# A change to a kernel

A Trainium2 kernel in raw Bass. Each change is traced through the code before it is run; then its result is given, and at the end why.

## The inputs

From the reference program:

~~~python
kernel_name = 'mk_flamingo_gated_d1_seqx_r4_20d72e'
~~~

The reference program's inputs, by name, type and shape:

~~~text
x: float32 [8, 512, 256]
ctx_1024: float32 [8, 64, 256]
mask_Bx1xSxS2_if1: int32 [8, 1, 512, 64]
g_xattn: float32 [1]
g_ffn: float32 [1]
L0_xattn_Wq: float32 [256, 256]
L0_xattn_bq: float32 [256]
L0_xattn_Wo: float32 [256, 256]
L0_xattn_bo: float32 [256]
L0_ffn_kernel: bfloat16 [256, 256]
L0_ffn_input_scale: float32 [1]
L0_ffn_kernel_scale: float32 [1]
L0_ffn_bias: bfloat16 [256]
~~~

## The kernel

This version passes the check below. Parts that the changes do not touch are left out, as marked.

~~~python
from contextlib import ExitStack
import numpy as np
import concourse.bass as bass
from concourse import mybir
ALU = mybir.AluOpType
ACT = mybir.ActivationFunctionType
AX_X = mybir.AxisListType.X
F32 = mybir.dt.float32
F32R = mybir.dt.float32r
BF16 = mybir.dt.bfloat16
FP8 = mybir.dt.float8e4
I32 = mybir.dt.int32
P = 128
MASKED = -(2.0 ** 100)
EPS = 1e-5
FP8_MAX = 240.0
# ... lines 17 to 20 left out
    ident = np.eye(P, dtype=np.float32)
    own_head = (row[:, None] // DK == np.arange(P // DK)[None, :]).astype(np.float32)
    own_half = ((np.arange(D)[None, :] // DK) % 2 == row[:, None] // KEYS).astype(np.float32)
    den = np.zeros((P, 2, 2, 2, 8), np.float32)
# ... lines 25 to 37 left out
def build(nc, x, mask, mask_t, ctx_t, ctx_v, wq_t, bq_col, bq_row, wo_t, bo_row, gates, w_ffn, s_in, s_k, bias_row,
          const_f32, const_b16, out):
    B, S, D = x.shape
    KEYS = mask.shape[2]
    H = 16
    DK = D // H
    TILES = S // P
    HALVES = D // P
    HPH = P // DK
    GROUPS = 4
    SHIFT_ROWS = KEYS + 2 * H
    PAIR = 2 * DK
    STACK = 3 * PAIR
    PAIRS_PER_HALF = P // PAIR
    BO_ROWS = 96
    STAGED = 16 * 3 * PAIRS_PER_HALF
    assert (S, D, KEYS, DK, HALVES) == (512, 256, 64, 16, 2) and B % 2 == 0
    with ExitStack() as ctx:
        def sb(name, shape, dt=F32):
            return ctx.enter_context(nc.sbuf_tensor(name, shape, dt))
        def sem(name):
            return ctx.enter_context(nc.semaphore(name))
        cf = sb("cf", [P, P + HPH + D + 64 + 2])
        ident = cf[:, 0:P]
# ... lines 62 to 65 left out
        cb = sb("cb", [P, P + 8 * P + P], BF16)
        ident_b = cb[:, 0:P]
        shift_w = cb[:, P:9 * P].rearrange("p (g c) -> p g c", g=8)
        ones_b = cb[:, 9 * P:10 * P]
        wq = sb("wq", [P, HALVES, D])
        wq_hi = sb("wq_hi", [P, HALVES, D], F32R)
        wq_lo = sb("wq_lo", [P, HALVES, D], F32R)
        wo = sb("wo", [P, HALVES, D])
        wo_hi = sb("wo_hi", [P, HALVES, D], F32R)
        wo_lo = sb("wo_lo", [P, HALVES, D], F32R)
        bq = sb("bq", [P, HALVES])
        bq_line = sb("bq_line", [1, D])
        ones_line = sb("ones_line", [1, P])
        bo_rest = sb("bo_rest", [BO_ROWS, D])
        bo_part = [sb(f"bo_part{n}", [BO_ROWS, D], BF16) for n in range(2)]
        bo_rows = sb("bo_rows", [BO_ROWS, D], BF16)
# ... lines 82 to 88 stand in the diff
        wf_q = sb("wf_q", [P, HALVES, D], BF16)
        bias_b = sb("bias_b", [P, D], BF16)
        ctxT = sb("ctxT", [P, HALVES, B * KEYS])
        kT = sb("kT", [P, HALVES, B * KEYS])
        kT_hi = sb("kT_hi", [P, HALVES, B * KEYS], F32R)
        kT_lo = sb("kT_lo", [P, HALVES, B * KEYS], F32R)
        k_stack = sb("k_stack", [STACK, HALVES, PAIRS_PER_HALF, B * KEYS], F32R)
        minus_half = sb("minus_half", [P, TILES])
        x_all = sb("x_all", [P, B, TILES, D])
        mask_i = [sb(f"mask_i{p}", [P, TILES, KEYS], I32) for p in range(2)]
        mask_ti = [sb(f"mask_ti{p}", [KEYS, S], I32) for p in range(2)]
        ctx2 = [sb(f"ctx2{p}", [P, HALVES, P]) for p in range(2)]
        stats = sb("stats", [P, TILES, 6])
        mv = sb("mv", [P, TILES, 2])
        vare = sb("vare", [P, TILES])
        rstd = sb("rstd", [P, TILES])
# ... lines 105 to 120 left out
        pv = [sb(f"pv{p}", [P, HALVES, S]) for p in range(2)]
        den = sb("den", [P, S])
        rden = sb("rden", [P, TILES * H])
        rden_x = sb("rden_x", [P, TILES, HALVES, P])
        att = sb("att", [P, HALVES, S])
        att_hi = sb("att_hi", [P, HALVES, S], F32R)
        att_lo = sb("att_lo", [P, HALVES, S], F32R)
        wf_f, wf_c = (att[:, m].rearrange("p (k d) -> p k d", k=HALVES) for m in range(2))
        wf_e = pv[1][:, 0].rearrange("p (k d) -> p k d", k=HALVES)
        stats2 = sb("stats2", [P, TILES, 6])
        mv2 = sb("mv2", [P, TILES, 2])
        vare2 = sb("vare2", [P, TILES])
        rstd2 = sb("rstd2", [P, TILES])
        u = sb("u", [P, TILES, D], BF16)
        u8 = sb("u8", [P, HALVES, S], FP8)
        y = sb("y", [P, TILES, D], BF16)
        yb = sb("yb", [P, TILES, D], BF16)
        score = [ctx.enter_context(nc.psum_tensor(f"score{s}", [P, 2 * S], F32)) for s in range(2)]
        pv_ps = ctx.enter_context(nc.psum_tensor("pv_ps", [P, S], F32))
        den_ps = ctx.enter_context(nc.psum_tensor("den_ps", [P, S], F32))
        front_ps = ctx.enter_context(nc.psum_tensor("front_ps", [P, S], F32))
# ... lines 142 to 147 stand in the diff
        x_rest_loaded = sem("x_rest_loaded")
        m_loaded = [sem(f"m_loaded{p}") for p in range(2)]
        wqhi_ready = sem("wqhi_ready")
        wqlo_ready = sem("wqlo_ready")
        wohi_ready = sem("wohi_ready")
        wolo_ready = sem("wolo_ready")
        tanh_ready = sem("tanh_ready")
# ... lines 155 to 157 left out
        scales_ready = sem("scales_ready")
        wfq_ready = sem("wfq_ready")
        wf_step = sem("wf_step")
        kt_done = sem("kt_done")
        kt_ready = sem("kt_ready")
        kthi_ready = sem("kthi_ready")
        ktlo_ready = sem("ktlo_ready")
        k_staged = sem("k_staged")
# ... lines 166 to 191 left out
        shift_ready = sem("shift_ready")
        b_done = sem("b_done")
        exp_done = sem("exp_done")
        pv_done = sem("pv_done")
        pv_copied = sem("pv_copied")
        den_copied = sem("den_copied")
        dent_done = sem("dent_done")
        rden_ready = sem("rden_ready")
        rdenx_ready = sem("rdenx_ready")
        rdent_done = sem("rdent_done")
        att_ready = sem("att_ready")
        atthi_ready = sem("atthi_ready")
        attlo_ready = sem("attlo_ready")
        wo_done = sem("wo_done")
        x1_ready = sem("x1_ready")
        stats2_done = sem("stats2_done")
        mv2_done = sem("mv2_done")
        vare2_done = sem("vare2_done")
        rstd2_done = sem("rstd2_done")
        u_ready = sem("u_ready")
        ut_done = sem("ut_done")
        u8_ready = sem("u8_ready")
        y_done = sem("y_done")
        y_ready = sem("y_ready")
# ... lines 216 to 222 stand in the diff
                eng.wait_ge(s, n)
        def wait_all(eng, first, *rest):
            rest = [(s, n) for s, n in rest if not (isinstance(n, int) and n <= 0)]
            for _, n in rest:
                if not isinstance(n, int):
# ... lines 228 to 231 left out
        def all_iterations(eng, iteration):
            def plain(i):
                iteration(i, i % 2, ahead=i + 2 < B, front=0 <= i + 1 < B, current=0 <= i < B, rear=0 <= i - 1 < B,
                          tail=i - 2 >= 0)
            for i in range(-2, 2):
                plain(i)
# ... lines 238 to 244 stand in the diff
        block = ctx.enter_context(nc.Block())
        @block.sync
        def _(sp):
            def batch_loads(b, p):
# ... lines 249 to 256 stand in the diff
            def stack_q(f):
                wait(sp, b_done, 4 * f)
                wait(sp, qhi_ready, 2 * f + 2)
                wait(sp, qlo_ready, 2 * f + 2)
                stack(q_stack, (q_hi, q_lo, q_hi), q_staged)
            def next_loads(b, k, p):
                wait_all(sp, (c_loaded, 16 * C_LOADS), (m_loaded[p], 48 * k), (mb_ready, b - 1), (mt_ready, b - 1),
# ... lines 264 to 288 stand in the diff
                if load:
                    next_loads(i + 3, half + 1, h)
            iteration(-1, 0, 0, load=True)
            iteration(0, 0, 1, load=True)
            with sp.Fori(0, (B - 4) // 2) as k:
                for h in range(2):
# ... lines 295 to 300 stand in the diff
            pool.memset(ones_line[:], 1.0)
            pool.memset(bo_rows[:], 0.0).then_inc(half_ready, 1)
            pool.wait_ge(half_ready, 1)
            def mask_bias(f, p):
                wait_all(pool, (half_ready, 1), (m_loaded[p], masks_of(f, p)),
                         (a_done, 4 * f))
                pool.tensor_scalar(mbias[:], mask_i[p][:], 0.0, MASKED, ALU.is_equal, ALU.mult).then_inc(mb_ready, 1)
            def mask_bias_by_key(e, p):
                wait_all(pool, (half_ready, 1), (m_loaded[p], masks_of(e, p)),
                         (b_done, 4 * e - 4))
                pool.tensor_scalar(shift[p][0:KEYS, :], mask_ti[p][:], 0.0, MASKED, ALU.is_equal,
                                   ALU.mult).then_inc(mt_ready, 1)
            def inverse_deviation(b, agg, first, result, first_done, result_done, agg_done, free):
                wait_all(pool, (half_ready, 1), (agg_done, b + 1),
                         (free, b))
                pool.tensor_scalar(first[:], agg[:, :, 1], EPS, None, ALU.add).then_inc(first_done, 1)
                wait(pool, first_done, b + 1)
                pool.tensor_tensor(result[:], first[:], minus_half[:], ALU.pow).then_inc(result_done, 1)
            def block_keys(f):
# ... lines 320 to 327 left out
                ins.then_inc(khi_ready, 1)
            def q_low(f, m):
                wait(pool, qhi_ready, 2 * f + m + 1)
                wait(pool, q_staged, STAGED * f)
                pool.tensor_tensor(q_lo[:, m], qf[:, m], q_hi[:, m].bitcast(F32), ALU.subtract).then_inc(qlo_ready, 1)
            def att_low(r, m):
                wait(pool, atthi_ready, 2 * r + m + 1)
                pool.tensor_tensor(att_lo[:, m], att[:, m], att_hi[:, m].bitcast(F32), ALU.subtract).then_inc(attlo_ready, 1)
            def split_bo():
                pool.wait_ge(w_loaded, 16 * W_LOADS)
                for n in range(2):
                    pool.tensor_copy(bo_part[n][:], bo_rest[:]).then_inc(bo_step, 1)
                    pool.wait_ge(bo_step, 2 * n + 1)
                    pool.tensor_tensor(bo_rest[:], bo_rest[:], bo_part[n][:], ALU.subtract).then_inc(bo_step, 1)
                    pool.wait_ge(bo_step, 2 * n + 2)
                for n, part in enumerate((bo_part[0], bo_part[1], bo_rest)):
# ... lines 344 to 350 stand in the diff
                    inverse_deviation(t, mv2, vare2, rstd2, vare2_done, rstd2_done, mv2_done, u_ready)
# ... lines 352 to 357 stand in the diff
                    q_low(f, 0)
                    q_low(f, 1)
                if ahead:
                    mask_bias_by_key(e, pc)
# ... lines 362 to 376 stand in the diff
                wait(act, zt_done, 2 * f + m + 1)
                wait(act, q_done, 2 * f)
                nc.scalar.activation(z_hi[:, m], front_ps[:, :], ACT.Copy).then_inc(zhi_ready, 1)
            def q_high(f, m):
# ... lines 381 to 383 left out
                nc.scalar.activation(q_hi[:, m], qf[:, m], ACT.Copy).then_inc(qhi_ready, 1)
            def exp(c, g):
                wait(act, b_done, 4 * c + g + 1)
                wait(act, pv_done, 4 * c + g - 3)
                nc.scalar.activation(probs[:, 2 * g:2 * g + 2], score[g % 2][:, :].rearrange("p (a s) -> p a s", a=2),
                                     ACT.Exp, scale=float(DK) ** -0.5).then_inc(exp_done, 1)
            def key_pairs(f, p):
                if isinstance(f, int) and f == 0:
                    act.wait_ge(k_staged, STAGED)
# ... lines 393 to 399 left out
            def den_copy(c):
                wait(act, pv_done, 4 * c + 4)
                wait(act, dent_done, c)
                nc.scalar.activation(den[:], den_ps[:, :], ACT.Copy).then_inc(den_copied, 1)
            def spread_reciprocals(r):
                wait(act, rden_ready, r + 1)
                nc.scalar.activation(rden_x[:].rearrange("p t m (h e) -> p (t m h) e", e=DK),
                                     rden[:].unsqueeze(2).broadcast_to((P, TILES * H, DK)),
                                     ACT.Copy).then_inc(rdenx_ready, 1)
            def u_quantise(t):
                wait_all(act, (scales_ready, 1), (ut_done, t + 1))
                nc.scalar.activation(u8[:], rear_b.rearrange("p (m s) -> p m s", m=HALVES), ACT.Copy,
                                     scale=sc[:, 3:4], saturate=False).then_inc(u8_ready, 1)
            def shift_copy(f, p):
                wait(act, nmt_done, f + 1)
                wait(act, b_done, 4 * f - 4)
                nc.scalar.activation(shift[p][KEYS:SHIFT_ROWS, :], front_b[KEYS:SHIFT_ROWS, 0:S],
                                     ACT.Copy).then_inc(shift_ready, 1)
            def pv_copy(c, p, m):
                wait(act, pv_done, 4 * c + 2 * m + 2)
                wait(act, att_ready, 2 * c - 2)
                nc.scalar.activation(pv[p][:, m], pv_ps[:, :], ACT.Copy).then_inc(pv_copied, 1)
# ... lines 422 to 439 stand in the diff
                    exp(c, 0)
                    exp(c, 1)
                if front:
                    z_high(f, 1)
                if rear:
                    spread_reciprocals(r)
                if current:
                    exp(c, 2)
                if tail:
                    u_quantise(t)
# ... lines 450 to 453 left out
                if tail:
                    y_scale(t, 0)
# ... lines 456 to 459 left out
                if tail:
                    y_scale(t, 1)
                if front:
                    key_pairs(f, pf)
# ... lines 464 to 466 left out
                if rear:
                    att_high(r, 0)
                    att_high(r, 1)
                if front:
# ... lines 471 to 480 stand in the diff
                dve.wait_ge(wqhi_ready, 1)
                nc.vector.tensor_tensor(wq_lo[:], wq[:], wq_hi[:].bitcast(F32), ALU.subtract).then_inc(wqlo_ready, 1)
                for m in range(HALVES):
                    dve.wait_ge(kt_done, m + 1)
                    nc.vector.tensor_scalar(kT[:, m], score[0][:, m * S:(m + 1) * S], bq[:, m:m + 1], None,
                                            ALU.add).then_inc(kt_ready, 1)
# ... lines 487 to 523 stand in the diff
                    ins = nc.vector.bn_stats(st[:, n], x_all[:, bass.ds(b, 1), n].rearrange("p a d -> p (a d)"))
                ins.then_inc(first_done, 1)
                wait_all(dve, (x_loaded[0], 16), (first_done, b + 1))
                for n in range(TILES):
                    ins = nc.vector.bn_aggr(agg[:, n], st[:, n])
                ins.then_inc(second_done, 1)
            def first_stats(e):
                if isinstance(e, int) and e < 2:
                    dve.wait_ge(x_loaded[e], 16)
                else:
                    dve.wait_ge(x_rest_loaded, 16)
                layer_norm_stats(e, stats, mv, stats_done, mv_done)
            def first_norm(e):
                wait(dve, rstd_done, e + 1)
                wait(dve, zt_done, 2 * e)
                for n in range(TILES):
                    ins = nc.vector.tensor_scalar(z[:, n], x_all[:, bass.ds(e, 1), n].rearrange("p a d -> p (a d)"),
                                                  mv[:, n, 0:1], rstd[:, n:n + 1], ALU.subtract, ALU.mult)
                ins.then_inc(z_ready, 1)
# ... lines 543 to 551 left out
            def q_float(f, m):
# ... lines 553 to 555 left out
                nc.vector.scalar_tensor_tensor(qf[:, m], front_ps[:, :], bq[:, m:m + 1], flag[:], ALU.add,
                                               ALU.mult).then_inc(qf_ready, 1)
            def block_values(f, p):
                wait(dve, v_done, f + 1)
                wait(dve, pv_done, 4 * f - 4)
                nc.vector.tensor_tensor(v_blk[p][:], front_ps[:, 0:D], own_half, ALU.mult).then_inc(vblk_ready, 1)
            def row_max(f, n):
                wait(dve, a_done, 4 * f + n + 1)
                nc.vector.tensor_reduce(negmax[:, n], score[n % 2][:, :].rearrange("p (h j) -> p h j", h=H), AX_X,
                                        ALU.max, negate=True).then_inc(max_done, 1)
            def split_max(f):
                wait(dve, max_done, 4 * f + 4)
                wait(dve, nmt_done, f)
                nc.vector.tensor_copy(negmax_b[:, :, 0], negmax[:]).then_inc(nmhi_ready, 1)
# ... lines 570 to 590 stand in the diff
                for n in range(TILES):
                    ins = nc.vector.tensor_scalar(u[:, n], x_all[:, bass.ds(t, 1), n].rearrange("p a d -> p (a d)"),
                                                  mv2[:, n, 0:1], rstd2[:, n:n + 1], ALU.subtract, ALU.mult)
                ins.then_inc(u_ready, 1)
            def add_bias(t, h):
                wait(dve, y_ready, 2 * t + h + 1)
                nc.vector.tensor_tensor(yb[:, 2 * h:2 * h + 2], y[:, 2 * h:2 * h + 2],
                                        bias_b[:].unsqueeze(1).broadcast_to((P, 2, D)), ALU.add).then_inc(yb_ready, 1)
            def output(t, h):
                wait(dve, yb_ready, 2 * t + h + 1)
                xb = x_all[:, bass.ds(t, 1), 2 * h:2 * h + 2].rearrange("p a t d -> p (a t d)")
                nc.vector.scalar_tensor_tensor(xb, yb[:, 2 * h:2 * h + 2].rearrange("p t d -> p (t d)"), tgate[:, 1:2],
                                               xb, ALU.mult, ALU.add).then_inc(out_ready, 1)
# ... lines 604 to 632 stand in the diff
                if front:
                    block_values(f, pf)
                if tail:
# ... lines 636 to 643 stand in the diff
                if ahead:
                    unmasked_flag(e)
# ... lines 646 to 677 stand in the diff
                    wait(pe, shift_ready, f)
                else:
                    wait(pe, zlo_ready, 2 * f + 1)
                for t in range(TILES):
                    ins = nc.tensor.transpose(front_ps[:, t * P:(t + 1) * P], z[:, t, m * P:(m + 1) * P], ident)
                ins.then_inc(zt_done, 1)
            def q_project(f, m):
# ... lines 685 to 687 left out
                if isinstance(f, int) and f == 0 and m == 0:
                    pe.wait_ge(wqlo_ready, 1)
                steps = [(a, b, k) for k in range(HALVES) for a, b in ((wq_hi, z_hi), (wq_lo, z_hi), (wq_hi, z_lo))]
                for n, (a, b, k) in enumerate(steps):
                    ins = mm(front_ps[:, :], a[:, k, m * P:(m + 1) * P], b[:, k], start=(n == 0),
                             stop=(n == len(steps) - 1))
                ins.then_inc(q_done, 1)
# ... lines 695 to 744 left out
            def weigh_values(c, p, g):
# ... lines 746 to 756 left out
                for n in range(2):
# ... lines 758 to 760 left out
                    ins = mm(den_ps[32 * jd:32 * jd + 32, :], den_w[:, m], probs[:, pair], start=(m == 0), stop=(m == 1))
                ins.then_inc(pv_done, 1)
            def den_transpose(r):
                wait(pe, den_copied, r + 1)
                wait(pe, x1_ready, 2 * r)
                for t in range(TILES):
                    ins = nc.tensor.transpose(rear_ps[:, t * P:(t + 1) * P], den[:, t * P:(t + 1) * P], ident)
                ins.then_inc(dent_done, 1)
            def rden_transpose(r, m):
                wait(pe, rdenx_ready, r + 1)
                if m == 0:
                    wait(pe, y_ready, 2 * r)
                if m == 1:
                    wait(pe, att_ready, 2 * r + 1)
# ... lines 775 to 789 stand in the diff
                        mm(dst, a[:, m, t * P:(t + 1) * P], w[:, m], start=(n == 0), stop=False)
                    ins = mm(dst, ones_b[0:BO_ROWS], bo_rows[:], start=False, stop=True)
                ins.then_inc(wo_done, 1)
            def u_transpose(r, rear):
                wait(pe, u_ready, r + 1)
                if rear:
                    wait(pe, rden_ready, r + 2)
                else:
                    wait(pe, x1_ready, 2 * r + 2)
                for m in range(HALVES):
                    for t in range(TILES):
                        ins = nc.tensor.transpose(rear_b[:, m * S + t * P:m * S + (t + 1) * P],
                                                  u[:, t, m * P:(m + 1) * P], ident_b)
                ins.then_inc(ut_done, 1)
            def ffn(r, h):
                if h == 0:
                    wait_all(pe, (wfq_ready, 1), (u8_ready, r + 1))
                else:
                    wait_all(pe, (wfq_ready, 1), (y_ready, 2 * r + 1))
                for t in (2 * h, 2 * h + 1):
                    for m in range(HALVES):
                        ins = mm(rear_ps[:, (t % 2) * D:(t % 2 + 1) * D], u8[:, m, t * P:(t + 1) * P], wf_q[:, m],
                                 start=(m == 0), stop=(m == HALVES - 1))
                ins.then_inc(y_done, 1)
            def iteration(i, pc, ahead, front, current, rear, tail):
# ... lines 815 to 853 left out
                if front:
                    scores_by_query(f, pf, 0)
                    scores_by_query(f, pf, 1)
                if ahead:
                    count_masked(e, pc)
                if front:
                    scores_by_query(f, pf, 2)
                if rear:
                    out_project(r, 0)
                if front:
                    scores_by_query(f, pf, 3)
                if rear:
                    out_project(r, 1)
# ... lines 867 to 872 stand in the diff
    import numpy as _np
    import concourse.bacc as _bacc
    from concourse import mybir as _mybir
# ... lines 876 to 911 left out
~~~

## The check

Each version is built for the chip and then run in the instruction-level simulator with its race detector on. The run must end, and the outputs must be finite and agree with the reference within bounds. A version can fail by a data race, a semaphore race, a deadlock, NaN or inf, wrong values, a read of memory that it has not written, or a refusal by the build. The simulator fills memory that was never written with NaN and refuses most reads of bytes that still belong to an earlier tile.

## Change 1, to the kernel above

~~~diff
--- before.py
+++ after.py
@@ -82,7 +82,7 @@
         gate = sb("gate", [P, 2])
         tgate = sb("tgate", [P, 2])
         scale_in = sb("scale_in", [P, 2])
-        sc = sb("sc", [P, 8])
+        sc = sb("sc", [P, 9])
         wf = sb("wf", [P, HALVES, D], BF16)
         wf_8 = sb("wf_8", [P, HALVES, D], FP8)
         wf_8h = sb("wf_8h", [P, HALVES, D], FP8)
@@ -142,6 +142,10 @@
         rear_ps = ctx.enter_context(nc.psum_tensor("rear_ps", [P, S], F32))
         front_b = front_ps[:, :].bitcast(BF16)
         rear_b = rear_ps[:, :].bitcast(BF16)
+        last_den, last_rden, last_wo = front_ps[:, :], (score[0][:, 0:S], score[0][:, S:2 * S]), (score[1][:, 0:S], score[1][:, S:2 * S])
+        last_u, last_y = (pv_ps[:, :].bitcast(BF16), rear_b), (den_ps[:, :], front_ps[:, :])
+        wq_loaded = sem("wq_loaded")
+        ctx_loaded = sem("ctx_loaded")
         c_loaded = sem("c_loaded")
         w_loaded = sem("w_loaded")
         x_loaded = [sem(f"x_loaded{b}") for b in range(2)]
@@ -216,7 +220,7 @@
         yb_ready = sem("yb_ready")
         out_ready = sem("out_ready")
         stored = sem("stored")
-        C_LOADS = 6
+        C_LOADS = 4
         W_LOADS = 7
         def wait(eng, s, n):
             if not (isinstance(n, int) and n <= 0):
@@ -238,7 +242,7 @@
             with eng.Fori(0, (B - 4) // 2) as k:
                 for h in range(2):
                     iteration(2 * k + (2 + h), h, ahead=True, front=True, current=True, rear=True, tail=True)
-            for i in range(B - 2, B + 2):
+            for i in range(B - 2, B):
                 plain(i)
         def masks_of(b, p):
             return 48 * ((b - p) // 2 + 1) if isinstance(b, int) else 24 * (b - p) + 48
@@ -249,8 +253,10 @@
                 sp.dma_start(mask_i[p][:], mask[b].rearrange("a (t p) j -> p (a t) j", p=P)).then_inc(m_loaded[p], 16)
                 sp.dma_start(mask_ti[p][:], mask_t[b].rearrange("a j s -> j (a s)")).then_inc(m_loaded[p], 16)
                 sp.dma_start(ctx2[p][:], ctx_v[b].rearrange("a (k p) n -> p (a k) n", p=P)).then_inc(m_loaded[p], 16)
-            def stack(dst, parts, staged):
+            def stack(dst, parts, staged, ready=(None, None, None)):
                 for n, part in enumerate(parts):
+                    if ready[n] is not None:
+                        sp.wait_ge(ready[n], 1)
                     for j in range(PAIRS_PER_HALF):
                         sp.dma_start(dst[PAIR * n:PAIR * (n + 1), :, j].bitcast(F32),
                                      part[PAIR * j:PAIR * (j + 1)].bitcast(F32)).then_inc(staged, 16)
@@ -264,25 +270,23 @@
                          (v_done, b - 1))
                 batch_loads(bass.ds(b, 1), p)
             sp.dma_start(x_all[:, 0], x[0].rearrange("(t p) d -> p t d", p=P)).then_inc(x_loaded[0], 16)
-            sp.dma_start(wq[:], wq_t.rearrange("(k p) n -> p k n", p=P)).then_inc(c_loaded, 16)
-            sp.dma_start(ctxT[:], ctx_t.rearrange("(k p) n -> p k n", p=P)).then_inc(c_loaded, 16)
+            sp.dma_start(wq[:], wq_t.rearrange("(k p) n -> p k n", p=P)).then_inc(wq_loaded, 16)
+            sp.dma_start(ctxT[:], ctx_t.rearrange("(k p) n -> p k n", p=P)).then_inc(ctx_loaded, 16)
+            sp.dma_start(cf[:], const_f32).then_inc(c_loaded, 16)
+            sp.dma_start(bq[:], bq_col).then_inc(c_loaded, 16)
+            sp.dma_start(cb[:], const_b16).then_inc(c_loaded, 16)
+            sp.dma_start(bq_line[:], bq_row).then_inc(c_loaded, 16)
             batch_loads(bass.ds(0, 1), 0)
-            sp.dma_start(cf[:], const_f32).then_inc(c_loaded, 16)
-            sp.dma_start(cb[:], const_b16).then_inc(c_loaded, 16)
-            sp.dma_start(bq[:], bq_col).then_inc(c_loaded, 16)
-            sp.dma_start(bq_line[:], bq_row).then_inc(c_loaded, 16)
             sp.dma_start(gate[:], gates.broadcast_to((P, 2))).then_inc(w_loaded, 16)
             sp.dma_start(bo_rest[:], bo_row.broadcast_to((BO_ROWS, D))).then_inc(w_loaded, 16)
             sp.dma_start(wo[:], wo_t.rearrange("(k p) n -> p k n", p=P)).then_inc(w_loaded, 16)
+            sp.dma_start(x_all[:, 1], x[1].rearrange("(t p) d -> p t d", p=P)).then_inc(x_loaded[1], 16)
+            batch_loads(bass.ds(1, 1), 1)
             sp.dma_start(wf[:], w_ffn.rearrange("(k p) n -> p k n", p=P)).then_inc(w_loaded, 16)
             sp.dma_start(scale_in[:, 0:1], s_in.broadcast_to((P, 1))).then_inc(w_loaded, 16)
             sp.dma_start(scale_in[:, 1:2], s_k.broadcast_to((P, 1))).then_inc(w_loaded, 16)
             sp.dma_start(bias_b[:], bias_row.broadcast_to((P, D))).then_inc(w_loaded, 16)
-            sp.dma_start(x_all[:, 1], x[1].rearrange("(t p) d -> p t d", p=P)).then_inc(x_loaded[1], 16)
-            batch_loads(bass.ds(1, 1), 1)
-            sp.wait_ge(kthi_ready, 1)
-            sp.wait_ge(ktlo_ready, 1)
-            stack(k_stack, (kT_hi, kT_hi, kT_lo), k_staged)
+            stack(k_stack, (kT_hi, kT_hi, kT_lo), k_staged, (kthi_ready, None, ktlo_ready))
             sp.dma_start(x_all[:, 2:B], x[2:B].rearrange("b (t p) d -> p b t d", p=P)).then_inc(x_rest_loaded, 16)
             def iteration(i, half, h, load):
                 stack_q(i + 1)
@@ -295,6 +299,13 @@
                     iteration(2 * k + (1 + h), k + 1, h, load=True)
             for i in range(B - 3, B - 1):
                 iteration(i, None, None, load=False)
+            sp.wait_ge(out_ready, 2 * B - 2)
+            sp.dma_start(out[B - 2].rearrange("(t p) d -> p t d", p=P), x_all[:, B - 2]).then_inc(stored, 16)
+            for h in range(2):
+                sp.wait_ge(out_ready, 2 * B - 1 + h)
+                sp.dma_start(out[B - 1, 2 * h * P:2 * (h + 1) * P].rearrange("(t p) d -> p t d", p=P),
+                             x_all[:, B - 1, 2 * h:2 * h + 2]).then_inc(stored, 16)
+            sp.wait_ge(stored, 16 * (B + 1))
         @block.gpsimd
         def _(pool):
             pool.memset(minus_half[:], -0.5)
@@ -344,7 +355,10 @@
                     pool.tensor_copy(bo_rows[32 * n:32 * n + 1], part[32 * n:32 * n + 1]).then_inc(bo_ready, 1)
                     pool.wait_ge(bo_ready, n + 1)
             def iteration(i, pc, ahead, front, current, rear, tail):
+                is_first = isinstance(i, int) and i == -2
                 is_second = isinstance(i, int) and i == -1
+                is_third = isinstance(i, int) and i == 0
+                later = ahead and not (isinstance(i, int) and i == -2)
                 f, r, e, t = i + 1, i - 1, i + 2, i - 2
                 pf = 1 - pc
                 if tail:
@@ -352,6 +366,8 @@
                 if front:
                     block_keys(f)
                     mask_bias(f, pf)
+                if is_second:
+                    split_bo()
                 if ahead:
                     inverse_deviation(e, mv, vare, rstd, vare_done, rstd_done, mv_done, z_ready)
                 if front:
@@ -362,15 +378,19 @@
                 if rear:
                     att_low(r, 0)
                     att_low(r, 1)
-                if is_second:
-                    split_bo()
             all_iterations(pool, iteration)
+            inverse_deviation(B - 2, mv2, vare2, rstd2, vare2_done, rstd2_done, mv2_done, u_ready)
+            for h in range(2):
+                half = slice(2 * h, 2 * h + 2)
+                pool.wait_ge(mv2_done, B + h)
+                pool.wait_ge(u_ready, B - 1)
+                pool.tensor_scalar(vare2[:, half], mv2[:, half, 1], EPS, None, ALU.add).then_inc(vare2_done, 1)
+                pool.wait_ge(vare2_done, B + h)
+                pool.tensor_tensor(rstd2[:, half], vare2[:, half], minus_half[:, half], ALU.pow).then_inc(rstd2_done, 1)
         @block.scalar
         def _(act):
-            act.wait_ge(c_loaded, 16 * C_LOADS)
+            act.wait_ge(wq_loaded, 16)
             nc.scalar.activation(wq_hi[:], wq[:], ACT.Copy).then_inc(wqhi_ready, 1)
-            act.wait_ge(w_loaded, 16 * W_LOADS)
-            nc.scalar.activation(tgate[:], gate[:], ACT.Tanh).then_inc(tanh_ready, 1)
             act.wait_ge(kt_ready, 2)
             nc.scalar.activation(kT_hi[:], kT[:], ACT.Copy).then_inc(kthi_ready, 1)
             def z_high(f, m):
@@ -422,18 +442,25 @@
             def att_high(r, m):
                 wait(act, att_ready, 2 * r + m + 1)
                 nc.scalar.activation(att_hi[:, m], att[:, m], ACT.Copy).then_inc(atthi_ready, 1)
+            def store(t):
+                wait(act, out_ready, 2 * t + 2)
+                act.dma_start(out[bass.ds(t, 1)].rearrange("a (n p) d -> p a n d", p=P),
+                              x_all[:, bass.ds(t, 1)]).then_inc(stored, 16)
             def y_scale(t, h):
                 wait(act, y_done, 2 * t + h + 1)
                 nc.scalar.activation(y[:, 2 * h:2 * h + 2], rear_ps[:, :].rearrange("p (a d) -> p a d", a=2), ACT.Copy,
                                      scale=sc[:, 4:5]).then_inc(y_ready, 1)
-            def store(t):
-                wait(act, out_ready, 2 * t + 2)
-                act.dma_start(out[bass.ds(t, 1)].rearrange("a (n p) d -> p a n d", p=P),
-                              x_all[:, bass.ds(t, 1)]).then_inc(stored, 16)
             def iteration(i, pc, ahead, front, current, rear, tail):
+                is_first = isinstance(i, int) and i == -2
                 is_second = isinstance(i, int) and i == -1
+                is_third = isinstance(i, int) and i == 0
+                later = ahead and not (isinstance(i, int) and i == -2)
                 c, f, r, t = i, i + 1, i - 1, i - 2
                 pf = 1 - pc
+                if is_second:
+                    act.wait_ge(w_loaded, 16 * W_LOADS)
+                    nc.scalar.activation(tgate[:], gate[:], ACT.Tanh).then_inc(tanh_ready, 1)
+                    nc.scalar.activation(wo_hi[:], wo[:], ACT.Copy).then_inc(wohi_ready, 1)
                 if front:
                     z_high(f, 0)
                 if current:
@@ -471,10 +498,21 @@
                     shift_copy(f, pf)
                 if tail:
                     store(t)
-                if is_second:
-                    nc.scalar.activation(wo_hi[:], wo[:], ACT.Copy).then_inc(wohi_ready, 1)
             all_iterations(act, iteration)
-            act.wait_ge(stored, 16 * B)
+            spread_reciprocals(B - 1)
+            u_quantise(B - 2)
+            att_high(B - 1, 0)
+            y_scale(B - 2, 0)
+            att_high(B - 1, 1)
+            y_scale(B - 2, 1)
+            for h in range(2):
+                act.wait_ge(ut_done, B + h)
+                nc.scalar.activation(u8[:, :, 2 * h * P:2 * (h + 1) * P],
+                                     last_u[h].rearrange("p (m s) -> p m s", m=HALVES)[:, :, 2 * h * P:2 * (h + 1) * P],
+                                     ACT.Copy, scale=sc[:, 3:4], saturate=False).then_inc(u8_ready, 1)
+                act.wait_ge(y_done, 2 * B - 1 + h)
+                nc.scalar.activation(y[:, 2 * h:2 * h + 2], last_y[h].rearrange("p (a d) -> p a d", a=2), ACT.Copy,
+                                     scale=sc[:, 4:5]).then_inc(y_ready, 1)
         @block.vector
         def _(dve):
             def split_projection():
@@ -487,37 +525,37 @@
             def split_keys():
                 dve.wait_ge(kthi_ready, 1)
                 nc.vector.tensor_tensor(kT_lo[:], kT[:], kT_hi[:].bitcast(F32), ALU.subtract).then_inc(ktlo_ready, 1)
-            def prepare_rear():
+            def prepare_scales():
                 dve.wait_ge(tanh_ready, 1)
                 dve.wait_ge(wohi_ready, 1)
                 nc.vector.tensor_tensor(wo_lo[:], wo[:], wo_hi[:].bitcast(F32), ALU.subtract).then_inc(wolo_ready, 1)
                 nc.vector.reciprocal(sc[:, 0:2], scale_in[:]).then_inc(wf_step, 1)
                 dve.wait_ge(wf_step, 1)
                 nc.vector.tensor_scalar(sc[:, 5:6], sc[:, 0:1], sc[:, 0:1], None, ALU.mult).then_inc(wf_step, 1)
-                nc.vector.tensor_scalar(wf_f, wf[:], sc[:, 1:2], None, ALU.mult).then_inc(wf_step, 1)
+                nc.vector.tensor_scalar(sc[:, 8:9], scale_in[:, 0:1], scale_in[:, 1:2], None, ALU.mult)
                 dve.wait_ge(wf_step, 2)
                 nc.vector.tensor_scalar(sc[:, 2:3], sc[:, 5:6], FP8_MAX ** 2 / D, None, ALU.is_gt).then_inc(wf_step, 1)
+                dve.wait_ge(wf_step, 3)
+                nc.vector.tensor_scalar(sc[:, 6:7], sc[:, 2:3], -0.5, 1.0, ALU.mult, ALU.add)
+                nc.vector.tensor_scalar(sc[:, 7:8], sc[:, 2:3], 1.0, None, ALU.add).then_inc(wf_step, 1)
                 dve.wait_ge(wf_step, 4)
+                nc.vector.tensor_scalar(sc[:, 3:4], sc[:, 0:1], sc[:, 6:7], None, ALU.mult)
+                nc.vector.tensor_scalar(sc[:, 4:5], sc[:, 8:9], sc[:, 7:8], None, ALU.mult).then_inc(scales_ready, 1)
+            def prepare_ffn():
+                nc.vector.tensor_scalar(wf_f, wf[:], sc[:, 1:2], None, ALU.mult).then_inc(wf_step, 1)
+                dve.wait_ge(wf_step, 5)
                 nc.vector.tensor_scalar(wf_c, wf_f, FP8_MAX, -FP8_MAX, ALU.min, ALU.max)
-                nc.vector.tensor_scalar(sc[:, 6:7], sc[:, 2:3], -0.5, 1.0, ALU.mult, ALU.add)
-                nc.vector.tensor_scalar(sc[:, 7:8], sc[:, 2:3], 1.0, None, ALU.add)
-                nc.vector.tensor_scalar(sc[:, 5:6], scale_in[:, 0:1], scale_in[:, 1:2], None,
-                                        ALU.mult).then_inc(wf_step, 1)
-                dve.wait_ge(wf_step, 5)
-                nc.vector.tensor_scalar(sc[:, 3:4], sc[:, 0:1], sc[:, 6:7], None, ALU.mult)
-                nc.vector.tensor_scalar(sc[:, 4:5], sc[:, 5:6], sc[:, 7:8], None, ALU.mult).then_inc(scales_ready, 1)
-                nc.vector.tensor_copy(wf_8[:], wf_c, saturate=False)
                 nc.vector.tensor_scalar(wf_8h[:], wf_f, 0.5, None, ALU.mult, saturate=False).then_inc(wf_step, 1)
                 dve.wait_ge(wf_step, 6)
-                nc.vector.tensor_scalar(wf_f, wf_8h[:], 2.0, None, ALU.mult)
-                nc.vector.tensor_scalar(wf_c, wf_8h[:], FP8_MAX / 2, -FP8_MAX / 2, ALU.min,
-                                        ALU.max).then_inc(wf_step, 1)
+                nc.vector.tensor_copy(wf_8[:], wf_c, saturate=False)
+                nc.vector.tensor_scalar(wf_f, wf_8h[:], 2.0, None, ALU.mult).then_inc(wf_step, 1)
                 dve.wait_ge(wf_step, 7)
-                nc.vector.scalar_tensor_tensor(wf_e.rearrange("p a b -> p (a b)"),
-                                               wf_c.rearrange("p a b -> p (a b)"), -2.0,
-                                               wf_f.rearrange("p a b -> p (a b)"), ALU.mult,
+                nc.vector.tensor_scalar(wf_c, wf_8h[:], FP8_MAX / 2, -FP8_MAX / 2, ALU.min, ALU.max).then_inc(wf_step, 1)
+                dve.wait_ge(wf_step, 8)
+                nc.vector.scalar_tensor_tensor(wf_e.rearrange("p a b -> p (a b)"), wf_c.rearrange("p a b -> p (a b)"),
+                                               -2.0, wf_f.rearrange("p a b -> p (a b)"), ALU.mult,
                                                ALU.add).then_inc(wf_step, 1)
-                dve.wait_ge(wf_step, 8)
+                dve.wait_ge(wf_step, 9)
                 nc.vector.tensor_tensor(wf_q[:], wf_8[:], wf_e, ALU.add).then_inc(wfq_ready, 1)
             def layer_norm_stats(b, st, agg, first_done, second_done):
                 for n in range(TILES):
@@ -570,21 +608,21 @@
                 wait(dve, nmhi_ready, f + 1)
                 nc.vector.tensor_tensor(negmax_b[:, :, 1], negmax[:], negmax_b[:, :, 0],
                                         ALU.subtract).then_inc(nm_ready, 1)
-            def reciprocals(r):
+            def reciprocals(r, ps):
                 wait(dve, dent_done, r + 1)
-                src = rear_ps[:, :].rearrange("p (t a b m h e) -> p t a b m h e", t=TILES, a=2, b=2, m=2, h=2)
+                src = ps.rearrange("p (t a b m h e) -> p t a b m h e", t=TILES, a=2, b=2, m=2, h=2)
                 dst = rden[:].rearrange("p (t m a b h) -> p t m a b h", t=TILES, m=2, a=2, b=2)
                 for a in range(2):
                     for m in range(HALVES):
                         ins = nc.vector.reciprocal(dst[:, :, m, a], src[:, :, 1 - a, :, m, :, 0])
                 ins.then_inc(rden_ready, 1)
-            def attend(r, p, m):
+            def attend(r, p, m, ps):
                 wait(dve, rdent_done, 2 * r + m + 1)
-                nc.vector.tensor_tensor(att[:, m], rear_ps[:, :], pv[p][:, m], ALU.mult).then_inc(att_ready, 1)
-            def residual(r, h):
+                nc.vector.tensor_tensor(att[:, m], ps, pv[p][:, m], ALU.mult).then_inc(att_ready, 1)
+            def residual(r, h, ps):
                 wait(dve, wo_done, 2 * r + h + 1)
                 xb = x_all[:, bass.ds(r, 1), 2 * h:2 * h + 2].rearrange("p a t d -> p (a t d)")
-                nc.vector.scalar_tensor_tensor(xb, rear_ps[:, :], tgate[:, 0:1], xb, ALU.mult,
+                nc.vector.scalar_tensor_tensor(xb, ps, tgate[:, 0:1], xb, ALU.mult,
                                                ALU.add).then_inc(x1_ready, 1)
             def second_norm(t):
                 wait(dve, rstd2_done, t + 1)
@@ -604,29 +642,37 @@
             def iteration(i, pc, ahead, front, current, rear, tail):
                 is_first = isinstance(i, int) and i == -2
                 is_second = isinstance(i, int) and i == -1
+                is_third = isinstance(i, int) and i == 0
+                later = ahead and not (isinstance(i, int) and i == -2)
                 f, r, e, t = i + 1, i - 1, i + 2, i - 2
                 pf = 1 - pc
+                if is_first:
+                    first_stats(e)
+                    dve.wait_ge(wq_loaded, 16)
+                    first_norm(e)
+                    dve.wait_ge(c_loaded, 16 * C_LOADS)
+                    split_projection()
+                    split_keys()
                 if front:
                     z_low(f, 0)
                 if rear:
-                    reciprocals(r)
+                    reciprocals(r, rear_ps[:, :])
                 if tail:
                     second_norm(t)
                 if front:
                     z_low(f, 1)
-                if is_first:
-                    dve.wait_ge(c_loaded, 16 * C_LOADS)
-                    split_projection()
+                if is_second:
+                    prepare_scales()
+                if is_third:
+                    prepare_ffn()
                 if front:
                     q_float(f, 0)
-                if ahead:
+                if later:
                     first_stats(e)
                 if front:
                     q_float(f, 1)
-                if ahead:
+                if later:
                     first_norm(e)
-                if is_first:
-                    split_keys()
                 if tail:
                     add_bias(t, 0)
                     output(t, 0)
@@ -636,8 +682,8 @@
                     add_bias(t, 1)
                     output(t, 1)
                 if rear:
-                    attend(r, pf, 0)
-                    attend(r, pf, 1)
+                    attend(r, pf, 0, rear_ps[:, :])
+                    attend(r, pf, 1, rear_ps[:, :])
                 if front:
                     row_max(f, 0)
                     row_max(f, 1)
@@ -646,32 +692,67 @@
                 if front:
                     row_max(f, 2)
                 if rear:
-                    residual(r, 0)
+                    residual(r, 0, rear_ps[:, :])
                 if front:
                     row_max(f, 3)
                     split_max(f)
                 if rear:
-                    residual(r, 1)
+                    residual(r, 1, rear_ps[:, :])
                     wait_all(dve, (x_loaded[0], 16), (x1_ready, 2 * r + 2))
                     layer_norm_stats(r, stats2, mv2, stats2_done, mv2_done)
-                if is_second:
-                    prepare_rear()
             all_iterations(dve, iteration)
+            r = B - 1
+            reciprocals(r, last_den)
+            second_norm(B - 2)
+            for m in range(HALVES):
+                attend(r, r % 2, m, last_rden[m])
+            for m in range(HALVES):
+                dve.wait_ge(atthi_ready, 2 * r + m + 1)
+                nc.vector.tensor_tensor(att_lo[:, m], att[:, m], att_hi[:, m].bitcast(F32),
+                                        ALU.subtract).then_inc(attlo_ready, 1)
+            add_bias(B - 2, 0)
+            add_bias(B - 2, 1)
+            output(B - 2, 0)
+            output(B - 2, 1)
+            for h in range(2):
+                residual(r, h, last_wo[h])
+                dve.wait_ge(x1_ready, 2 * r + h + 1)
+                for n in (2 * h, 2 * h + 1):
+                    ins = nc.vector.bn_stats(stats2[:, n], x_all[:, r, n])
+                ins.then_inc(stats2_done, 1)
+                dve.wait_ge(stats2_done, B + h)
+                for n in (2 * h, 2 * h + 1):
+                    ins = nc.vector.bn_aggr(mv2[:, n], stats2[:, n])
+                ins.then_inc(mv2_done, 1)
+            for h in range(2):
+                dve.wait_ge(rstd2_done, B + h)
+                for n in (2 * h, 2 * h + 1):
+                    ins = nc.vector.tensor_scalar(u[:, n], x_all[:, r, n], mv2[:, n, 0:1], rstd2[:, n:n + 1],
+                                                  ALU.subtract, ALU.mult)
+                ins.then_inc(u_ready, 1)
+            for h in range(2):
+                add_bias(r, h)
+                output(r, h)
         @block.tensor
         def _(pe):
             mm = nc.tensor.matmul
-            pe.wait_ge(c_loaded, 16 * C_LOADS)
+            pe.wait_ge(wq_loaded, 16)
+            pe.wait_ge(ctx_loaded, 16)
             for m in range(HALVES):
                 for k in range(HALVES):
                     ins = mm(score[0][:, m * S:(m + 1) * S], wq[:, k, m * P:(m + 1) * P], ctxT[:, k], start=(k == 0),
                              stop=(k == HALVES - 1))
                 ins.then_inc(kt_done, 1)
             def count_masked(e, p):
+                if isinstance(e, int) and e == 0:
+                    pe.wait_ge(c_loaded, 16 * C_LOADS)
                 wait(pe, mt_ready, e + 1)
                 wait(pe, vblk_ready, e)
                 mm(front_ps[:, :], ones_b[0:KEYS], shift[p][0:KEYS], start=True, stop=True).then_inc(masked_counted, 1)
             def z_transpose(f, m):
                 wait(pe, z_ready, f + 1)
+                if isinstance(f, int) and f == 0 and m == 0:
+                    pe.wait_ge(c_loaded, 16 * C_LOADS)
                 if m == 0 and isinstance(f, int) and f == 0:
                     wait(pe, flag_ready, 1)
                 elif m == 0:
@@ -775,15 +856,15 @@
                 for t in range(TILES):
                     ins = nc.tensor.transpose(rear_ps[:, t * P:(t + 1) * P], rden_x[:, t, m], ident)
                 ins.then_inc(rdent_done, 1)
-            def out_project(r, h):
+            def out_project(r, h, banks=None):
                 wait(pe, attlo_ready, 2 * r + 2)
                 if isinstance(r, int) and r == 0 and h == 0:
                     pe.wait_ge(wolo_ready, 1)
                     pe.wait_ge(bo_ready, 3)
-                if h == 1:
+                if h == 1 and not banks:
                     wait(pe, x1_ready, 2 * r + 1)
                 for t in (2 * h, 2 * h + 1):
-                    dst = rear_ps[:, (t % 2) * D:(t % 2 + 1) * D]
+                    dst = (banks[h] if banks else rear_ps[:, :])[:, (t % 2) * D:(t % 2 + 1) * D]
                     steps = [(a, w, m) for m in range(HALVES)
                              for a, w in ((att_hi, wo_hi), (att_lo, wo_hi), (att_hi, wo_lo))]
                     for n, (a, w, m) in enumerate(steps):
@@ -867,6 +948,41 @@
                 if front:
                     negmax_transpose(f, ahead)
             all_iterations(pe, iteration)
+            r = B - 1
+            pe.wait_ge(den_copied, B)
+            pe.wait_ge(shift_ready, B)
+            for t in range(TILES):
+                ins = nc.tensor.transpose(last_den[:, t * P:(t + 1) * P], den[:, t * P:(t + 1) * P], ident)
+            ins.then_inc(dent_done, 1)
+            u_transpose(B - 2, False)
+            pe.wait_ge(rdenx_ready, B)
+            pe.wait_ge(exp_done, 4 * B - 1)
+            for m in range(HALVES):
+                for t in range(TILES):
+                    ins = nc.tensor.transpose(last_rden[m][:, t * P:(t + 1) * P], rden_x[:, t, m], ident)
+                ins.then_inc(rdent_done, 1)
+            ffn(B - 2, 0)
+            pe.wait_ge(exp_done, 4 * B)
+            out_project(r, 0, last_wo)
+            ffn(B - 2, 1)
+            out_project(r, 1, last_wo)
+            pe.wait_ge(pv_copied, 2 * B)
+            pe.wait_ge(y_ready, 2 * B - 2)
+            for h in range(2):
+                pe.wait_ge(u_ready, B + h)
+                for m in range(HALVES):
+                    for t in (2 * h, 2 * h + 1):
+                        ins = nc.tensor.transpose(last_u[h][:, m * S + t * P:m * S + (t + 1) * P],
+                                                  u[:, t, m * P:(m + 1) * P], ident_b)
+                ins.then_inc(ut_done, 1)
+            for h in range(2):
+                pe.wait_ge(u8_ready, B + h)
+                pe.wait_ge(rden_ready, B)
+                for t in (2 * h, 2 * h + 1):
+                    for m in range(HALVES):
+                        ins = mm(last_y[h][:, (t % 2) * D:(t % 2 + 1) * D], u8[:, m, t * P:(t + 1) * P], wf_q[:, m],
+                                 start=(m == 0), stop=(m == HALVES - 1))
+                ins.then_inc(y_done, 1)
 _INS = ["x", "mask", "mask_t", "ctx_t", "ctx_v", "wq_t", "bq_col", "bq_row", "wo_t", "bo_row", "gates", "w_ffn", "s_in",
         "s_k", "bias_row", "const_f32", "const_b16"]
 def kernel(**inputs):
~~~

### Trace

1. Hunks in order.
   - `sc` becomes [P, 9].
   - Epilogue names map onto `front_ps`, `score[0]`, `score[1]`, `pv_ps`, `rear_b`, `den_ps`; semaphores `wq_loaded` and `ctx_loaded` are new.
   - `C_LOADS` goes 6 to 4. The static tail of `all_iterations` stops at B-1.
   - SP: `stack` takes per-part waits, loads are reordered, and the final stores and the `stored` wait move here.
   - Pool: `split_bo` is earlier; `inverse_deviation(B - 2)` and two half steps are added.
   - ACT: tanh and `wo_hi` move to iteration -1; an epilogue is added.
   - DVE: `prepare_rear` splits in two, the first stats and norm move up, three helpers take a bank, and an epilogue is added.
   - PE: start waits split; `out_project` takes `banks`; an epilogue is added.

2. Load counts. `c_loaded` now receives cf, bq, cb and bq_line: 4 × 16 = 64 = 16·`C_LOADS`. `w_loaded` still has seven loads. The opening matmuls read wq and ctxT and wait for both new semaphores. ACT's `wq_hi` waits for `wq_loaded`.

3. Can a constant be read before it lands? `count_masked(0)` uses `ones_b` and waits for `c_loaded`; `z_transpose(0, 0)` waits again before `ident`. DVE waits for `c_loaded` before `split_projection`, which reads `bq`. Pool no longer learns of `c_loaded` through `mv_done`, since `first_stats(0)` now precedes that wait. The reads in `block_keys` are left out. Anything ordered by `kthi_ready` inherits `kt_ready`, which follows DVE's wait. Printed lines show no unordered read.

4. Does startup deadlock? SP issues every first load but that of `x_all[:, 2:B]` before waiting on `kthi_ready`. DVE: `first_stats(0)` gives `mv_done` 1, Pool gives `rstd_done` 1, and DVE writes z. `split_projection` needs `wqhi_ready` and `kt_done`, neither dependent on later DVE work. The third stack part waits for `ktlo_ready`; the first two read `kT_hi` after `kthi_ready`. In iteration -1 `prepare_scales` needs ACT's tanh and `wo_hi`, which ACT issues first after `w_loaded`, a load-only count. Pool's `split_bo` also needs only loads. No cycle.

5. `wf_step` by hand. Reciprocal 1; `sc[5:6]` 2; `sc[8:9]` carries no increment; `sc[2:3]` 3; `sc[7:8]` 4. Is `sc[8:9]` finished when `sc[4:5]` reads it? It precedes the instructions giving 3 and 4, and the wait is for 4. The Trainium skill calls VectorE's queue strict FIFO, so the later completion covers it. The same holds for `sc[6:7]`. `wf_f` 5; `wf_c` plain, `wf_8h` 6; `wf_8` plain, `wf_f` again 7; `wf_c` again 8; `wf_e` 9; then `wf_q`. Each overwrite follows a wait covering the earlier readers: `wf_8` reads `wf_c` before 7, and `wf_c` is rewritten after 7. The arithmetic is unchanged.

6. `prepare_ffn` borrows `att` and `pv[1]` in iteration 0. Could ACT's `pv_copy(1, 1, 0)` write `pv[1]` first? It waits for `pv_done` 6. That needs scores of batch 1, hence `q_float(1)`, which DVE issues after `prepare_ffn`. The first `attend` is in iteration 1 on DVE itself, after DVE's wait for `wf_step` 9, which covers the last readers of `wf_f` and `wf_c`. Closed.

7. Epilogue, first banks. PE transposes `den` into `front_ps` after `den_copied` B and `shift_ready` B. The last front work is batch B-1's negated maxima, read by `shift_copy(B-1)`, the Bth `shift_ready`. `reciprocals` overwrites `rden`; ACT's spread for B-2 precedes `den_copied` B on ACT. `last_rden` lies in `score[0]`: its last reader is exp group 2, count 4(B-1)+3 = 4B-1, the waited value. `last_wo` lies in `score[1]`, covered by 4B. Each score tensor is 1024 fp32, two banks, so each half has its own bank and DVE may read half 0 while PE fills half 1.

8. Do the crossed waits stop? PE: dent, `u_transpose(B-2)`, rdent, `ffn(B-2,0)`, out 0, `ffn(B-2,1)`, out 1. ACT: spread, quantise, att_high 0, y 0, att_high 1, y 1. DVE: reciprocals, second_norm, attends, two att_lo, two add_bias. Out 0 needs `attlo_ready` 2B, hence att_high 1, hence y 0, hence `ffn(B-2,0)`, already issued. DVE's second add_bias needs y 1, hence `ffn(B-2,1)`, which follows out 0; att_lo precedes add_bias on DVE. It proceeds.

9. `attlo_ready` changes incrementing engine. Can Pool's increments mix with DVE's? Pool gives 2B-2. PE's `out_project(B-2)` waits for them, and DVE's `residual(B-2)` waits for `wo_done` before the epilogue. The same chain frees `att`, `att_hi` and `att_lo`.

10. Statistics counts. `mv2_done` ends the loop at B-1, then B and B+1. `vare2_done` and `rstd2_done` reach B-1 from `inverse_deviation(B-2)`, then B+h. `u_ready` is B-1 after `second_norm(B-2)`, which Pool awaits before rewriting `rstd2`. DVE has seen `rstd2_done` B-1 before rewriting `mv2`. Each half touches its own two columns. PE's `u_transpose(B-2)` finishes before `wo_done` 2B-1, so the new `u` writes do not collide with it.

11. Last FFN. `last_u[0]` is `pv_ps`, free at `pv_copied` 2B; `last_u[1]` is `rear_b`, free at `y_ready` 2B-2. A bf16 [P, 1024] view fills one bank; columns m·512+t·128 for t = 0,1 or 2,3 match ACT's slices. `ut_done` B+h, `u8_ready` B+h and `y_done` 2B-1+h match. ACT handles half 0 through `y_done` 2B-1 before writing u8 half 1, and PE's half 0 needs only `u8_ready` B. `last_y[0]` is `den_ps`, free since `den_copied` B; `last_y[1]` is `front_ps`, read by `reciprocals` and guarded by `rden_ready` B. ACT's overwrite of y follows `u_ready` B, after DVE's add_bias for B-2.

12. Stores. ACT stores t = 0 to B-3, that is B-2 DMAs; SP adds three, total B+1, as waited. `out_ready` 2B-2, 2B-1 and 2B match the output order; the two final halves are disjoint. The waited total needs every DMA, so no partial set can meet it.

13. Operands: DVE reads one PSUM tensor per instruction, Pool's new operands are SBUF, and bf16 transposes have even runs. `parity r % 2` equals the old `pf`.

14. Every tested count and bank closes. The riskiest new access is the last FFN writing `front_ps`, closed by `pe.wait_ge(rden_ready, B)`. The remaining doubt is unseen constant reads on Pool. Forecast: it passes.

Verdict before the run: it passes the check (chance of passing: 82 in 100).

### Result

The version passed the check.

## Why change 1 passed

A near version failed with a data race:

~~~text
PsumBankConflict: PSUM bank conflict (core 0): PE WRITE(pv_ps) and the earlier Activation READ(pv_ps) both use PSUM bank 4, partitions 0-31, and nothing orders them: the earlier instruction is Activation instruction #168 and engine PE is only synchronized with Activation instructions through #167.
Prior Instruction I-1005 : ACT Activation wait:S[ut_done]>=8 out=[dt.float8e4@u8_set:[[1024, 128], [512, 2], [1, 256]]] in=[dt.bfloat16@pv_ps_set:[[1024, 128], [512, 2], [1, 256]], 0, dt.float32@sc_set+3:[[9, 128], [1, 1]], 0] func=ActivationFunctionType.Copy  update:S[u8_ready]++1
[cut]
~~~

From that version to this one:

~~~diff
--- before.py
+++ after.py
@@ -144,5 +144,5 @@
         rear_b = rear_ps[:, :].bitcast(BF16)
         last_den, last_rden, last_wo = front_ps[:, :], (score[0][:, 0:S], score[0][:, S:2 * S]), (score[1][:, 0:S], score[1][:, S:2 * S])
-        last_u, last_y = pv_ps[:, :].bitcast(BF16), (den_ps[:, :], front_ps[:, :])
+        last_u, last_y = (pv_ps[:, :].bitcast(BF16), rear_b), (den_ps[:, :], front_ps[:, :])
         wq_loaded = sem("wq_loaded")
         ctx_loaded = sem("ctx_loaded")
@@ -509,5 +509,5 @@
                 act.wait_ge(ut_done, B + h)
                 nc.scalar.activation(u8[:, :, 2 * h * P:2 * (h + 1) * P],
-                                     last_u.rearrange("p (m s) -> p m s", m=HALVES)[:, :, 2 * h * P:2 * (h + 1) * P],
+                                     last_u[h].rearrange("p (m s) -> p m s", m=HALVES)[:, :, 2 * h * P:2 * (h + 1) * P],
                                      ACT.Copy, scale=sc[:, 3:4], saturate=False).then_inc(u8_ready, 1)
                 act.wait_ge(y_done, 2 * B - 1 + h)
@@ -968,9 +968,10 @@
             out_project(r, 1, last_wo)
             pe.wait_ge(pv_copied, 2 * B)
+            pe.wait_ge(y_ready, 2 * B - 2)
             for h in range(2):
                 pe.wait_ge(u_ready, B + h)
                 for m in range(HALVES):
                     for t in (2 * h, 2 * h + 1):
-                        ins = nc.tensor.transpose(last_u[:, m * S + t * P:m * S + (t + 1) * P],
+                        ins = nc.tensor.transpose(last_u[h][:, m * S + t * P:m * S + (t + 1) * P],
                                                   u[:, t, m * P:(m + 1) * P], ident_b)
                 ins.then_inc(ut_done, 1)
~~~

The riskiest place is the last batch's hand-over by halves. PE issues the transposes of both halves in one loop, and that loop waits only for `u_ready`, which DVE raises. `u8_ready`, which ACT raises after reading a half, is awaited only in the later FFN loop.

With one `last_u` in `pv_ps`, PE's second half could therefore write the bank while ACT was still reading the first. The message shows this. The ACT instruction waits `S[ut_done]>=8`, which is `B + h` with h = 0 and B = 8, as B is even. It reads `pv_ps` from column 0 and raises `u8_ready`; PE is synchronized only through #167, the instruction before it. The PE writer is a half 1 transpose: after the half 0 transposes that raise `ut_done` to 8, PE writes `pv_ps` nowhere else. Its columns differ from those read, but the message counts bank 4, partitions 0-31.

The line `last_u, last_y = (pv_ps[:, :].bitcast(BF16), rear_b), (den_ps[:, :], front_ps[:, :])` gives each half its own bank. `pe.wait_ge(y_ready, 2 * B - 2)` holds `rear_b` until ACT's last `y_scale(B - 2, 1)` has read it.

The deciding rule, from the message and the Trainium skill's PSUM page, is that two engines on one bank and quadrant need an order even at disjoint columns. By that page a TensorE write against a ScalarE read raises an error on the chip (not run here).

The trace in hindsight. The forecast was right. Step 11 decided it: it places half 0 in `pv_ps`, half 1 in `rear_b`, and frees each by `pv_copied` 2B and `y_ready` 2B-2, which recount correctly. It never sets PE's half 1 write against ACT's read of half 0, the pair that failed in the near version; step 7 made that kind of check for the score banks only. Step 1 is wrong on one small point: `wo_hi` was already in iteration -1 (`if is_second:`) and only moves from its end to its start; nothing later rests on it. Step 3 rested on left-out lines for the constants `block_keys` reads, and step 7 partly on the unprinted place of `den_copy` in ACT's order. The pass settles both for the simulator.

To carry over. When an epilogue splits a PSUM hand-over into halves, check whether the producer waits for the consumer of half 0 before it writes half 1. If not, the halves need that wait, or else a separate bank or quadrant each, freed from its earlier reader; disjoint columns are not enough.
